# A change to a kernel

A Trainium2 kernel in raw Bass. Each change is traced through the code before it is run; then its result is given, and at the end why.

## The inputs

From the reference program:

~~~python
kernel_name = 'mk_gnn_resnorm_d1_gnn_r32_d9e19a'
~~~

The reference program's inputs, by name, type and shape:

~~~text
x: float32 [3125, 128]
src: int32 [50000]
dst: int32 [50000]
L0_gnn_q1_w: float32 [128, 256]
L0_gnn_q1_b: float32 [256]
L0_gnn_k1_w: float32 [128, 256]
L0_gnn_k1_b: float32 [256]
L0_gnn_v1_w: float32 [128, 256]
L0_gnn_v1_b: float32 [256]
L0_gnn_s1_w: float32 [128, 128]
L0_gnn_s1_b: float32 [128]
L0_gnn_q2_w: float32 [128, 256]
L0_gnn_q2_b: float32 [256]
L0_gnn_k2_w: float32 [128, 256]
L0_gnn_k2_b: float32 [256]
L0_gnn_v2_w: float32 [128, 256]
L0_gnn_v2_b: float32 [256]
L0_gnn_s2_w: float32 [128, 128]
L0_gnn_s2_b: float32 [128]
L0_gnn_lin1_w: float32 [128, 128]
L0_gnn_lin1_b: float32 [128]
L0_gnn_lin2_w: float32 [128, 128]
L0_gnn_lin2_b: float32 [128]
~~~

## The kernel

This version passes the check below. Parts that the changes do not touch are left out, as marked.

~~~python
import concourse.bass as bass
import numpy as np
from concourse import mybir
from concourse.alu_op_type import AluOpType as ALU
from contextlib import ExitStack
P = 128
# ... lines 7 to 21 stand in the diff
GQ = 8
S_SLOTS = 9
DVE_EVERY = 6
TAIL_SLOTS = 24
NB = 3
G = 4
BR = G * HEADS + 2
ENDS = 97
MASK_TILE = 12
# ... lines 31 to 35 left out
C1 = F + 1
CW = HEADS * C1
ROW_SETS = -(-NBLK // G)
BIG = 1e30
# ... lines 40 to 47 stand in the diff
def group(g):
    k = min(G, BINS - g * G)
    return g * G, k, k * P
def program(nc, A, out):
    f32, i32, bf16 = mybir.dt.float32, mybir.dt.int32, mybir.dt.bfloat16
# ... lines 53 to 58 left out
    with ctx:
        def sb(name, shape, dt=f32):
            return ctx.enter_context(nc.sbuf_tensor(name, shape, dt))
        def sem(name):
            return ctx.enter_context(nc.semaphore(name))
        x_rows = sb("x_rows", [P, BINS, F])
# ... lines 65 to 71 stand in the diff
                n = int(np.prod(shape))
                w = n // 2 if dt == bf16 else n
                v = whole[:, used[0]:used[0] + w]
                used[0] += w
                v = v if dt == f32 else v.bitcast(dt)
                if len(shape) == 2:
                    v = v.rearrange("p (a b) -> p a b", a=shape[0])
                if len(shape) == 3:
# ... lines 80 to 86 stand in the diff
        dst_f = tmp([CT, P])
# ... lines 88 to 95 stand in the diff
        wk = tmp([2, HEADS * F])
        wqT = tmp([4, F])
        wkT = tmp([4, C1])
# ... lines 99 to 101 left out
        tmp = lender(table_f[:, MASK_TILE:BINS, :].rearrange("p t c -> p (t c)"))
        dl_r = tmp([NBLK, P])[0:BLK]
        dl_rb = tmp([NBLK, P], bf16)[0:BLK]
        same = tmp([NBLK, P], bf16)[0:BLK]
        firsts = tmp([STEPS])[0:2]
# ... lines 107 to 118 stand in the diff
        stats = tmp([BINS, 6])
        mv = tmp([BINS, 2])
        vare = tmp([BINS])
        std = tmp([BINS])
        rstd = tmp([BINS])
        shift = tmp([BINS])
        prev_i = sb("prev_i", [P, CT], i32)
# ... lines 126 to 144 stand in the diff
        in_first = sb("in_first", [BLK, NBLK, P], bf16)
        first_hot = sb("first_hot", [P, NBLK])
        ident = sb("ident", [P, P])
        ones = sb("ones", [2, P])
        zeros = sb("zeros", [P, CW])
        col_f = sb("col_f", [P, P])
# ... lines 151 to 156 stand in the diff
        bk = sb("bk", [P, 2, HEADS])
        bias_rows = sb("bias_rows", [BR, 2, G * F])
        ratio = sb("ratio", [BR, 2, P])
        qk = sb("qk", [P, 2, CW])
        bias3 = sb("bias3", [65, 2, CW], bf16)
# ... lines 162 to 169 stand in the diff
        a_row = sb("a_row", [BLK, HEADS, P])
        a_end = sb("a_end", [BLK, 4, P])
        m_end = sb("m_end", [BLK, 4])
        run_f = sb("run_f", [2, BLK + 1])
        run_b = sb("run_b", [2, BLK + 1])
        link_m = sb("link_m", [2, 2, BLK])
# ... lines 176 to 188 stand in the diff
        bank_u = [ps[:, i, :] for i in (3, 4, 5)]
        bank_s, bank_r = ps[:, 6, :], ps[:, 7, :]
        bank_x = [ps[:, 0, :], ps[:, 1, :]]
        bank_h1 = ps[:, 2, :]
# ... lines 193 to 203 stand in the diff
        S = {n: sem(n) for n in SEMS}
        got = [sem(f"got{k}") for k in range(GQ)]
# ... lines 206 to 208 left out
        banks = [bank_s, bank_r]
# ... lines 210 to 212 left out
        PREP = 3 + ROW_SETS
        NAMES = [("q1", "q2"), ("k1", "k2"), ("v1", "v2"), ("s1", "s2"), ("lin1", "lin2")]
        AHEAD = {"ACT": 2, "DVE": 3}
        SCAN_LINKS = 9
# ... lines 217 to 223 left out
            return link_
        def rev(t):
# ... lines 226 to 239 stand in the diff
            t = c = 0
            while c < STEPS:
                j = next((j for j in range(NBLK) if 0 <= t - STARTS[j + 1] < S_SLOTS), None)
# ... lines 243 to 253 left out
        for a, _, cs in slots():
# ... lines 255 to 259 left out
        def _(sp):
# ... lines 261 to 269 left out
            sp.wait_ge(S["pads_set"], 3)
            with nc.allow_non_contiguous_dma(reason="one value of each chunk"):
                lastcol = dst_d[0:FULL * P].rearrange("(c e) -> c e", e=P)[:, P - 1:P]
                sp.dma_start(prev_i[1:P, 0:1], lastcol[0:P - 1, :]).then_inc(S["edges_in"], 16)
# ... lines 274 to 288 left out
            for l in range(2):
                for q in range(per_layer):
# ... lines 291 to 297 left out
                    if l == 0 and (q == 0 or w != BLOCK_OF[q * BC - 1] // G):
                        sp.wait_ge(rows_out[w], 16 * len(range(G * w, min(G * (w + 1), NBLK))))
# ... lines 300 to 302 left out
                if l == 0:
                    for g in range(NGR):
                        t0, k, _ = group(g)
# ... lines 306 to 308 left out
            for g in range(NGR):
                t0, k, _ = group(g)
                sp.wait_ge(S["y_ready"], g + 1)
                if t0 + k < BINS:
                    sp.dma_start(out[t0 * P:(t0 + k) * P, :].rearrange("(t p) f -> p t f", p=P),
                                 x_rows[:, t0:t0 + k, :]).then_inc(S["y_out"], 16)
                else:
                    assert k == 1
                    sp.dma_start(out[t0 * P:NODES, :], x_rows[0:NODES - t0 * P, t0, :]).then_inc(S["y_out"], 16)
            sp.wait_ge(S["y_out"], 16 * NGR)
        @block.gpsimd
        def _(pool):
            def iota(t, step, n, base_step):
                return nc.gpsimd.iota(t, [[step, n]], base=0, channel_multiplier=base_step,
                                      allow_small_or_imprecise_dtypes=True)
            nc.gpsimd.memset(src_i[:, CT - 1, :], 0).then_inc(S["src_pad"], 1)
            iota(col_f[:, :], 1, P, 0)
            iota(part_f[:, :], 0, 1, 1).then_inc(S["frame_set"], 1)
            nc.gpsimd.memset(dst_i[:, CT - 1, :], PAD_NODE).then_inc(S["pads_set"], 1)
            nc.gpsimd.memset(prev_i[:, 0:1], 0)
            nc.gpsimd.memset(prev_i[:, 1:CT], PAD_NODE).then_inc(S["pads_set"], 1)
            nc.gpsimd.memset(x_rows[:, BINS - 1, :], 0.0).then_inc(S["pads_set"], 1)
            nc.gpsimd.memset(bias_rows[:, :, :], 0.0).then_inc(S["pads_set"], 1)
            nc.gpsimd.memset(ratio[:, :, :], 1.0)
# ... lines 333 to 342 stand in the diff
                    for k in range(2):
                        pool.wait_ge(h_saved[k], 16 * len(range(k, NGR, 2)))
                    nc.gpsimd.memset(gathered[:, :, F:C1], 1.0).then_inc(S["ones_set"], 1)
                for c in range(CHUNKS):
                    n = l * CHUNKS + c
                    if l == 0 and c in (0, P):
                        pool.wait_ge(S["prep_copied" if c else "src_e_ready"], 1)
                    if c >= RING:
                        pool.wait_ge(S["u_ready"], l * STEPS + c - RING + SPAN + 1)
# ... lines 352 to 358 left out
        def _(act):
            for l in range(2):
                for n, t in enumerate((wq, wk, wv, wskip, wlin)):
                    act.dma_start(t[:, l, :], A[f"L0_gnn_{NAMES[n][l]}_w"][:, :]).then_inc(S["weights_in"], 16)
            act.wait_ge(S["pads_set"], 4)
            with nc.allow_non_contiguous_dma(reason="biases as columns"):
                for l in range(2):
                    def bias(n):
                        return A[f"L0_gnn_{NAMES[n][l]}_b"]
                    for n, t in enumerate((bq, bk)):
                        act.dma_start(t[:, l, :], bias(n).rearrange("(h k) -> k h", h=HEADS)).then_inc(S["weights_in"], 16)
                    for t in range(G):
                        act.dma_start(bias_rows[HEADS * t:HEADS * (t + 1), l, t * F:(t + 1) * F],
                                      bias(2).rearrange("(h k) -> h k", h=HEADS)).then_inc(S["weights_in"], 16)
                    for n in (3, 4):
                        act.dma_start(bias_rows[BR - 5 + n:BR - 4 + n, l, :].rearrange("o (t k) -> o t k", t=G),
                                      bias(n).rearrange("(o a k) -> o a k", o=1, a=1).to_broadcast([1, G, F])
                                      ).then_inc(S["weights_in"], 16)
# ... lines 377 to 385 left out
            for m in range(4):
# ... lines 387 to 389 left out
                nc.scalar.mul(qk_bias[:, l, h * C1:(h + 1) * C1], bank_u[m % 2][:, 256:256 + C1],
                              F ** -0.5).then_inc(S["qk_ready"], 1)
            for g in range(NGR):
                t0, k, w = group(g)
                act.wait_ge(S["x_tp"], g + 1)
                nc.scalar.copy(xT[:, t0 * P:t0 * P + w], bank_x[g % 2][:, 0:w]).then_inc(S["xT_ready"], 1)
            def split(l, k):
                n = l * BINS + k
                if k < BINS:
                    if l == 0 and k == MASK_TILE:
                        act.wait_ge(S["masks_ready"], 1)
                        for w in range(ROW_SETS):
                            act.wait_ge(rows_out[w], 16 * len(range(G * w, min(G * (w + 1), NBLK))))
# ... lines 403 to 406 left out
                    nc.scalar.copy(table[:, k, 0, :], bank_u[n % NB][:, 0:CW]).then_inc(S["part1"], 1)
                if k >= 1:
                    act.wait_ge(S["left_ready"], n)
                    nc.scalar.copy(table[:, k - 1, 1, :], left[:, (n - 1) % 2, :]).then_inc(S["part2"], 1)
            def scan(l, j, piece):
# ... lines 412 to 416 left out
                if piece == 4:
                    act.wait_ge(S["drop_ready"], s + 1)
                    nc.scalar.activation(shrink[:, :], drop[:, 1:2], ACT.Exp,
                                         scale=-1.0).then_inc(S["shrink_ready"], 1)
                if piece == 8:
                    act.wait_ge(S["off_tp"], s + 1)
                    nc.scalar.copy(below[:, j % 2, :, 0:r], bank_s[:, 256:256 + 2 * r].rearrange("p (h e) -> p h e", h=HEADS)
                                   ).then_inc(S["below_ready"], 1)
# ... lines 425 to 431 stand in the diff
                if c == STARTS[j]:
                    act.wait_ge(S["below_ready"], l * NBLK + j + 1)
# ... lines 434 to 436 left out
                    act.wait_ge(S["apart_act"], made(l, c, False))
                if n >= UN:
# ... lines 439 to 445 stand in the diff
                for k in range(T_AHEAD + 1):
                    split(l, k)
                for t, (a, s, cs) in enumerate(slots()):
# ... lines 449 to 452 left out
                    if a is not None and a + T_AHEAD + 1 <= BINS:
                        split(l, a + T_AHEAD + 1)
                    k = None if a is None else a - LATE_MASKS - 2
# ... lines 456 to 462 stand in the diff
                        for k in range(c + AHEAD["ACT"] if c else 0, min(c + AHEAD["ACT"] + 1, STEPS)):
                            if not by_dve[k]:
                                far_apart(l, k)
                        weigh(l, c)
                for g in range(NGR + 3):
                    if g < NGR:
                        t0, k, w = group(g)
                        m = l * NGR + g
                        act.wait_ge(S["uT_tp"], m + 1)
# ... lines 472 to 480 stand in the diff
                        act.wait_ge(S["h_tp"], q + 1)
                        nc.scalar.copy(xT[:, t0 * P:t0 * P + w], bank_b[:, 0:w]).then_inc(S["hT_ready"], 1)
                    if l == 1 and 2 <= g < NGR + 2:
                        t0, k, _ = group(g - 2)
                        act.wait_ge(S["var_ready"], g - 1)
                        nc.scalar.activation(std[:, t0:t0 + k], vare[:, t0:t0 + k], ACT.Sqrt).then_inc(S["std_ready"], 1)
                    if l == 1 and g >= 3:
                        t0, k, _ = group(g - 3)
                        act.wait_ge(S["shift_ready"], g - 2)
                        for t in range(t0, t0 + k):
                            last = nc.scalar.activation(x_rows[:, t, :], x_rows[:, t, :], ACT.Identity,
                                                        scale=rstd[:, t:t + 1], bias=shift[:, t:t + 1])
                        last.then_inc(S["y_ready"], 1)
        @block.tensor
        def _(pe):
            PE = mybir.EngineType.PE
            pe.wait_ge(S["ident_ready"], 1)
            pe.wait_ge(S["src_ready"], 1)
            nc.tensor.transpose(bank_t[0][:, 0:P], src_f[:, 0, :], ident[:, :]).then_inc(S["src_tp"], 1)
            def prepare(r):
# ... lines 501 to 503 left out
                if r == 0:
                    pe.wait_ge(S["src_ready"], 2)
                    for t in range(1, CT):
                        last = nc.tensor.transpose(b[:, t * P:(t + 1) * P], src_f[:, t, :], ident[:, :])
                elif r in (1, PREP - 1):
                    src = ends if r == 1 else dst_f
                    for t in range(CT):
                        last = nc.tensor.matmul(b[0:ENDS if r == 1 else P, 0:STEPS], src[:, t, :], sel[:, t, :],
                                                start=(t == 0), stop=(t == CT - 1))
                else:
                    for j in range(G * (r - 2), min(G * (r - 1), NBLK)):
# ... lines 515 to 521 stand in the diff
                if g >= 2:
                    pe.wait_ge(S["xT_ready"], g - 1)
# ... lines 524 to 527 left out
            pe.wait_ge(S["sel_ready"], 1)
            prepare(1)
            pe.wait_ge(S["src_e_ready"], 1)
            pe.wait_ge(S["weights_in"], 16 * N_WEIGHT_DMA)
            for m in range(4):
                l, h = divmod(m, 2)
                if m >= 2:
                    pe.wait_ge(S["weights_tp_copied"], m - 1)
# ... lines 536 to 541 stand in the diff
                l, h = divmod(m, 2)
                pe.wait_ge(S["weights_tp_copied"], m + 1)
# ... lines 544 to 549 left out
            pe.wait_ge(S["x_in"], 32)
            for g in range(NGR):
                x_tiles(g)
            def late_prepare(a):
# ... lines 554 to 558 left out
                if a == LATE_MASKS:
                    pe.wait_ge(S["prep_copied"], PREP)
                    nc.tensor.matmul(bank_r[:, 0:STEPS], ones[0:1, :], firsts[0:1], start=True, stop=True
                                     ).then_inc(S["first_mm"], 1)
            def make_t(l, k):
# ... lines 564 to 567 left out
                if k % G == 0:
                    pe.wait_ge(S[("xT_ready", "hT_ready")[l]], k // G + 1)
# ... lines 570 to 572 left out
                if n >= NB:
                    pe.wait_ge(S["left_ready"], n - NB + 1)
# ... lines 575 to 577 left out
            def make_skip(l, g):
                t0, k, _ = group(g)
# ... lines 580 to 586 left out
            def step_t(l, t, b):
                n = l * STEPS + t
                if t % BC == 0:
                    pe.wait_ge(S["hot_t_ready"], n // BC + 1)
                if n >= NB:
                    pe.wait_ge(S["alpha_ready"], n - NB + 1)
# ... lines 593 to 597 left out
            def step_u(l, c, slot):
                n = l * STEPS + c
# ... lines 600 to 610 stand in the diff
                    pe.wait_ge(S["alpha_ready"], l * STEPS + STARTS[j + 1])
                    for h in range(HEADS):
                        last = nc.tensor.transpose(bank_s[0:r, h * P:(h + 1) * P], alpha[:, j % 2, h, 0:r], ident[:, :])
# ... lines 614 to 620 left out
                if piece == 4:
                    pe.wait_ge(S["link_m_ready"], s + 1)
                    for n in range(2):
                        last = nc.tensor.transpose(bank_r[0:r, 256 + 2 * n:258 + 2 * n], link_m[:, n, 0:r],
# ... lines 625 to 632 stand in the diff
                    for h in range(HEADS):
                        last = nc.tensor.transpose(bank_s[:, 256 + h * r:256 + (h + 1) * r], a_off[0:r, h, :],
                                                   ident[0:r, 0:r])
                    last.then_inc(S["off_tp"], 1)
            for l in range(2):
# ... lines 638 to 640 left out
                for t, (a, s, cs) in enumerate(slots()):
                    if l == 0:
                        late_prepare(a)
                    if a is not None:
                        if a + T_AHEAD + 2 < BINS:
# ... lines 646 to 656 stand in the diff
                    if s is not None:
                        scan(l, *s)
                    for c in cs:
                        if c == 0:
                            slot = slots_of(PE, 0)
                        elif c % RB == 0:
                            slot = slot_next
# ... lines 664 to 668 left out
                for g in range(NGR + 2):
                    if g < NGR:
                        t0, k, w = group(g)
# ... lines 672 to 674 left out
                        pe.wait_ge(S["un_ready"], m + 1)
                        if g >= 1:
# ... lines 677 to 687 stand in the diff
                        t0, k, w = group(q)
                        m = l * NGR + q
                        if q >= 2:
                            pe.wait_ge(S["rows_read"], m - 1)
                        pe.wait_ge(S["uT0_ready"], m + 1)
                        pe.wait_ge(S["uT1_ready"], m + 1)
# ... lines 694 to 702 left out
                    if l == 0 and g >= 2:
                        q = g - 2
                        t0, k, w = group(q)
# ... lines 706 to 712 left out
        def _(dve):
            DVE = mybir.EngineType.DVE
            V = nc.vector
            step = chain(dve, S["dve_step"])
            dve.wait_ge(S["frame_set"], 1)
            V.tensor_scalar(ident[:, :], col_f[:, :], part_f[:, 0:1], None, ALU.is_equal).then_inc(S["ident_ready"], 1)
            dve.wait_ge(S["src_in"], 16 * 3)
            V.tensor_copy(src_f[:, 0, :], src_i[:, 0, :]).then_inc(S["src_ready"], 1)
            V.tensor_copy(src_f[:, 1:CT, :], src_i[:, 1:CT, :]).then_inc(S["src_ready"], 1)
            dve.wait_ge(S["src_tp"], 1)
            V.tensor_copy(src_e[:, 0:P], bank_t[0][:, 0:P]).then_inc(S["src_e_ready"], 1)
            def copied(r, ins):
                ins.then_inc(S["prep_copied"], 1)
            dve.wait_ge(S["prep_mm"], 1)
            copied(0, V.tensor_copy(src_e[:, P:CT * P], bank_s[:, P:CT * P]))
            dve.wait_ge(S["consts_set"], 1)
            V.memset(dl_r, 0.0)
            step(V.memset(ones_b[:, :], 0.0))
# ... lines 731 to 745 stand in the diff
                                              in1=ring_f[:, 1 + m % 2, :], op0=ALU.is_ge, op1=ALU.add)
                step(last)
# ... lines 748 to 755 left out
            for t in range(CT):
                last = V.scalar_tensor_tensor(out=sel[:, t, :], in0=step_f, scalar=keyprev[:, t:t + 1],
                                              in1=before[:, t, :], op0=ALU.is_gt, op1=ALU.mult)
            last.then_inc(S["sel_ready"], 1)
# ... lines 760 to 783 stand in the diff
                dve.wait_ge(S["qk_mm"], m)
                V.tensor_copy(bq_wide, bq[:, m // 2, m % 2:m % 2 + 1].to_broadcast([P, P])
# ... lines 786 to 794 left out
            def split(l, k):
                n = l * BINS + k
                if k < BINS:
# ... lines 798 to 800 left out
                    V.tensor_tensor(left[:, n % 2, :], bank_u[n % NB][:, 0:CW], table[:, k, 0, :],
                                    ALU.subtract).then_inc(S["left_ready"], 1)
                if k >= 1:
                    dve.wait_ge(S["part2"], n)
                    V.tensor_tensor(table[:, k - 1, 2, :], left[:, (n - 1) % 2, :], table[:, k - 1, 1, :],
                                    ALU.subtract).then_inc(S["part3"], 1)
            def penalty(o, i):
                return V.tensor_scalar(o, i, 1.0, BIG, ALU.subtract, ALU.mult)
            def masks():
# ... lines 810 to 821 left out
                penalty(carry_f[:, :], carry_f[:, :])
                step(penalty(carry_b[:, :], rev(joined)))
# ... lines 824 to 830 stand in the diff
                for w in range(1, ROW_SETS):
                    if a == LATE_ROWS + 2 * w - 1:
# ... lines 833 to 839 stand in the diff
                    masks()
                if a == LATE_MASKS + 1:
                    first_hots()
            def one_hot_t(q):
                dve.wait_ge(dl_in[q % 2], 16 * (q // 2 + 1))
                V.tensor_scalar(hot_t[:, q % 2, :, :].rearrange("p k e -> p (k e)"), dl_bc[:, q % 2, :],
                                part_f[:, 0:1], None, ALU.is_equal).then_inc(S["hot_t_ready"], 1)
# ... lines 847 to 859 left out
                last.then_inc(S["alpha_ready"], 1)
            def far_apart(l, c):
# ... lines 862 to 868 stand in the diff
                dve.wait_ge(S["skip_mm"], l * NGR + g + 1)
                product = bank_x[g % 2][:, 0:w].rearrange("p (t f) -> p t f", t=k)
                if l == 0:
                    V.tensor_copy(skip[:, t0:t0 + k, :], product).then_inc(S["skip_read"], 1)
                else:
                    rows = x_rows[:, t0:t0 + k, :]
                    V.tensor_tensor(rows, rows, product, ALU.add).then_inc(S["skip_read"], 1)
            def step_add(l, c, b):
                n = l * STEPS + c
                if n >= 1:
# ... lines 879 to 885 stand in the diff
                p0, r = STARTS[j], SIZES[j]
                if piece == 1:
# ... lines 888 to 893 left out
                if piece == 3:
# ... lines 895 to 901 left out
                    V.tensor_tensor(link_m[:, 1, 0:r], run_b[:, BLK - r + 1:BLK + 1], linkneg[:, p0 + 1:p0 + r + 1],
                                    ALU.add).then_inc(S["link_m_ready"], 1)
                    ln(V.scalar_tensor_tensor(out=drop[:, 0:1], in0=run_b[:, BLK - r:BLK - r + 1], scalar=run_f[:, 0:1],
                                              in1=run_f[:, 0:1], op0=ALU.max, op1=ALU.subtract))
                    V.tensor_tensor(drop[:, 1:2], drop[:, 0:1], link[:, p0:p0 + 1], ALU.mult).then_inc(S["drop_ready"], 1)
                    ln(V.tensor_copy(run_f[:, 0:1], run_f[:, r:r + 1]))
# ... lines 908 to 916 stand in the diff
                        last = V.tensor_tensor_scan(rev(max_b[0:r, h, :]), seg_b[0:r, j, :], rev(a_row[0:r, h, :]),
                                                    link_c[0:r, 2 + h:3 + h], ALU.add, ALU.max)
                    last.then_inc(S["scan_step"], 1)
                if piece == 6:
                    dve.wait_ge(S["scan_step"], s * SCAN_LINKS + 6)
                    ln(V.tensor_tensor(max_s[0:r, :, :], max_f[0:r, :, :], max_b[0:r, :, :], ALU.max))
                    V.tensor_tensor(a_off[0:r, :, :], a_row[0:r, :, :], max_s[0:r, :, :], ALU.subtract
# ... lines 924 to 930 stand in the diff
                s = l * NBLK + j
# ... lines 932 to 941 stand in the diff
                if l == 1:
                    step(V.memset(run_f[:, 0:1], -BIG))
# ... lines 944 to 948 left out
                for t, (a, s, cs) in enumerate(slots()):
                    if l == 0:
                        late_prepare(a)
                    if a is not None:
# ... lines 953 to 956 left out
                        if a == 0:
                            slot = slots_of(DVE, 0)
                        elif a % RB == 0:
                            slot = slot_next
# ... lines 961 to 965 left out
                    for c in cs:
                        if c == 0:
                            dve.wait_ge(S["acc_clear"], (l + 1) * BINS)
# ... lines 969 to 977 left out
                        if c % RB == RB - LOAD_AHEAD and c + LOAD_AHEAD < STEPS:
                            b_next = bins_of(DVE, c + LOAD_AHEAD)
# ... lines 980 to 984 left out
                dve.wait_ge(S["u_added"], (l + 1) * STEPS)
                dve.wait_ge(S["skip_read"], (l + 1) * NGR)
# ... lines 987 to 993 stand in the diff
                    ln = chain(dve, S["node_step"], 2 * m)
                    ln(V.tensor_scalar(d, sums[:, :, F], 1e-16, float(HEADS), ALU.add, ALU.mult))
# ... lines 996 to 1002 stand in the diff
                        normalise(g + 1)
                    if l == 0 and g < NGR:
                        t0, k, w = group(g)
# ... lines 1006 to 1012 stand in the diff
                        dve.wait_ge(S["projected"], l * NGR + q + 1)
                        if l == 0:
# ... lines 1015 to 1017 left out
                            V.tensor_tensor(h_out[q % 2][:, 0:k, :], skip[:, t0:t0 + k, :],
                                            bank_p[q % 2][:, 0:w].rearrange("p (t f) -> p t f", t=k),
                                            ALU.add).then_inc(S["rows_read"], 1)
                        else:
                            rows = x_rows[:, t0:t0 + k, :]
                            V.tensor_tensor(rows, rows, bank_p[q % 2][:, 0:w].rearrange("p (t f) -> p t f", t=k),
                                            ALU.add).then_inc(S["rows_read"], 1)
# ... lines 1025 to 1031 left out
                            V.tensor_scalar(vare[:, t0:t0 + k], mv[:, t0:t0 + k, 1], EPS_LN, None,
                                            ALU.add).then_inc(S["var_ready"], 1)
                    if l == 1 and g >= 3:
                        t0, k, _ = group(g - 3)
# ... lines 1036 to 1057 left out
~~~

## The check

Each version is built for the chip and then run in the instruction-level simulator with its race detector on. The run must end, and the outputs must be finite and agree with the reference within bounds. A version can fail by a data race, a semaphore race, a deadlock, NaN or inf, wrong values, a read of memory that it has not written, or a refusal by the build. The simulator fills memory that was never written with NaN and refuses most reads of bytes that still belong to an earlier tile. The race detector takes semaphore waits and drains, with what follows from them, as order. Queue order serves between TensorE's matmuls and transposes, except in the row-tile case below; on another engine it does not order a compute instruction's write after an earlier compute instruction's read, whatever the distance. It also counts as data races, when nothing orders them, two engines on one PSUM bank and 32-partition quadrant, reads included; two matmuls from different row tiles of one tiling mode into one bank and quadrant; and two Pool instructions in which different Q7 cores both read or both write the same 16 partitions, the cores being counted from each operand's start partition. A wait on an engine's compute instruction covers its earlier compute instructions. Most reads of SBUF or PSUM bytes last written under another tensor's name are refused, padding included.

## Change 1, to the kernel above

~~~diff
--- before.py
+++ after.py
@@ -7,15 +7,17 @@
 NODES, EDGES, F, HEADS = 3125, 50000, 128, 2
 CHUNKS = -(-EDGES // P)
 BINS = -(-NODES // P)
+HB = P // HEADS
+HBINS = -(-NODES // HB)
 SLOTS = BINS * P
-PAD_NODE = SLOTS - 1
+PAD_NODE = HBINS * HB - 1
 FULL = EDGES // P
 TAIL = EDGES - FULL * P
 CT = -(-CHUNKS // P)
-SIZES = (26, 36, 44) + 4 * (48,) + (44, 40, 34)
+SIZES = (26, 36, 46) + 5 * (50,) + (46, 36)
 STARTS = tuple(int(n) for n in np.cumsum((0,) + SIZES))
 NBLK, BLK, STEPS = len(SIZES), max(SIZES), STARTS[-1]
-RING = 98
+RING = 118
 UN = 4
 RB, LOAD_AHEAD = 8, 4
 BC = 8
@@ -40,8 +42,8 @@
 EPS_LN = 1e-5
 FAR = -1e4
 BLOCK_OF = tuple(j for j in range(NBLK) for _ in range(SIZES[j]))
-assert CHUNKS + BINS - 1 <= STEPS and STEPS % BC == 0 and STEPS % RB == 0
-SPAN = BINS - 1
+assert CHUNKS + HBINS - 1 <= STEPS and STEPS % BC == 0 and STEPS % RB == 0
+SPAN = HBINS - 1
 assert RING > SPAN + max(SIZES) + S_SLOTS + 1 and CHUNKS < 4 * RING
 assert LATE_ROWS + 2 * (ROW_SETS - 1) < LATE_DST and LATE_MASKS + T_AHEAD + 2 <= MASK_TILE
 assert LATE_MASKS + 2 + BINS <= SIZES[0] + S_SLOTS
@@ -65,7 +67,7 @@
         xT = sb("xT", [P, SLOTS])
         gathered = sb("gathered", [P, RING, C1])
         table = sb("table", [P, BINS, 3, CW], bf16)
-        acc = sb("acc", [P, BINS, CW])
+        acc = sb("acc", [P, 2 * BINS, C1])
         def lender(whole):
             used = [0]
             def lend(shape, dt=f32):
@@ -80,7 +82,7 @@
                     v = v.rearrange("p (a b c) -> p a b c", a=shape[0], b=shape[1])
                 return v
             return lend
-        tmp = lender(acc[:, :, :].rearrange("p t c -> p (t c)"))
+        tmp = lender(acc[:, :, :].rearrange("p b c -> p (b c)"))
         src_i = tmp([CT, P], i32)
         dst_i = tmp([CT, P], i32)
         src_f = tmp([CT, P])
@@ -88,8 +90,8 @@
         before = tmp([CT, STEPS])
         sel = tmp([CT, STEPS])
         step_f = tmp([STEPS])
-        step128 = tmp([STEPS])
-        ends = sb("ends", [P, CT, ENDS])
+        step64 = tmp([STEPS])
+        ends = xT[:, 0:CT * ENDS].rearrange("p (t e) -> p t e", t=CT)
         table_f = table[:, :, :, :].rearrange("p t a c -> p t (a c)").bitcast(f32)
         tmp = lender(table_f[:, 0:MASK_TILE, :].rearrange("p t c -> p (t c)"))
         wq = tmp([2, HEADS * F])
@@ -107,12 +109,15 @@
         lasts = tmp([STEPS])[0:2]
         single = tmp([STEPS])[0:2]
         joined = tmp([STEPS])[0:2]
+        odd = tmp([STEPS])[0:1]
+        row64 = tmp([P])[0:1]
         tmp = lender(table_f[:, 0:MASK_TILE, :].rearrange("p t c -> p (t c)"))
         skip = tmp([BINS, F])
         tmp = lender(table_f[:, MASK_TILE:BINS, :].rearrange("p t c -> p (t c)"))
         h_out = [tmp([G, F]) for _ in range(2)]
         tmp = lender(gathered[:, :, :].rearrange("p s c -> p (s c)"))
-        u_n = [tmp([G * HEADS, C1]) for _ in range(2)]
+        u_n = [tmp([G * 2, C1]) for _ in range(2)]
+        has = [tmp([G, HEADS]) for _ in range(2)]
         uT = [tmp([HEADS, G * P]) for _ in range(2)]
         den = tmp([NGR, G * HEADS])
         rden = tmp([NGR, G * HEADS])
@@ -126,19 +131,20 @@
         lastbin_i = sb("lastbin_i", [P, CT], i32)
         prevbin_i = sb("prevbin_i", [P, CT], i32)
         chunk_f = sb("chunk_f", [P, CT])
-        chunk128 = sb("chunk128", [P, CT])
+        chunk64 = sb("chunk64", [P, CT])
         key = sb("key", [P, CT])
         keyprev = sb("keyprev", [P, CT])
-        part128 = sb("part128", [P, 1])
+        part64 = sb("part64", [P, 1])
         src_e = sb("src_e", [P, CT * P], i32)
         ring_f = sb("ring_f", [P, 3, CT])
         ndl_e = sb("ndl_e", [P, STEPS])
         bin_i = sb("bin_i", [1, STEPS], i32)
+        tile_i = sb("tile_i", [1, STEPS], i32)
         slot_i = sb("slot_i", [1, STEPS], i32)
-        link = sb("link", [2, STEPS + 1])
-        linkneg = sb("linkneg", [2, STEPS + 1])
-        carry_f = sb("carry_f", [2, STEPS])
-        carry_b = sb("carry_b", [2, STEPS])
+        link = sb("link", [2, STEPS + 1], bf16)
+        linkneg = sb("linkneg", [2, STEPS + 1], bf16)
+        carry_f = sb("carry_f", [2, STEPS], bf16)
+        carry_b = sb("carry_b", [2, STEPS], bf16)
         seg_f = sb("seg_f", [BLK, NBLK, P], bf16)
         seg_b = sb("seg_b", [BLK, NBLK, P], bf16)
         in_last = sb("in_last", [BLK, NBLK, P], bf16)
@@ -151,6 +157,8 @@
         col_b = sb("col_b", [P, P], bf16)
         ncol_b = sb("ncol_b", [P, P], bf16)
         part_f = sb("part_f", [P, 1])
+        node_f = sb("node_f", [P, 1])
+        head_of = sb("head_of", [2, P])
         wv = sb("wv", [P, 2, HEADS * F])
         wskip = sb("wskip", [P, 2, F])
         bq = sb("bq", [P, 2, HEADS])
@@ -162,8 +170,8 @@
         ones_b = sb("ones_b", [65, P], bf16)
         dl_bc = sb("dl_bc", [P, 2, BC * P], bf16)
         hot_t = sb("hot_t", [P, 2, BC, P], bf16)
-        apart = sb("apart", [P, UN, P], bf16)
-        whot = sb("whot", [P, UN, HEADS, P])
+        apart = sb("apart", [P, UN, HB], bf16)
+        whot = sb("whot", [P, UN, HEADS * HB])
         junk = sb("junk", [P, 2, HEADS, C1])
         alpha = sb("alpha", [P, 2, HEADS, BLK])
         below = sb("below", [P, 2, HEADS, BLK])
@@ -176,13 +184,11 @@
         link_c = sb("link_c", [BLK, 4])
         max_f = sb("max_f", [BLK, HEADS, P])
         max_b = sb("max_b", [BLK, HEADS, P])
-        max_s = sb("max_s", [BLK, HEADS, P])
-        a_off = sb("a_off", [BLK, HEADS, P])
+        max_s, a_off = max_f, max_b
         drop = sb("drop", [2, 2])
         shrink = sb("shrink", [2, 1])
-        shrink_d = sb("shrink_d", [2, 2])
-        shrink_1 = sb("shrink_1", [P, 2])
-        factor = sb("factor", [P, 2])
+        shrink_1 = sb("shrink_1", [P, 1])
+        factor = sb("factor", [P, 1])
         left = sb("left", [P, 2, CW])
         ps = ctx.enter_context(nc.psum_tensor("ps", [P, 8, 512], f32))
         bank_t = [ps[:, i, :] for i in (0, 1, 2)]
@@ -193,11 +199,11 @@
         bank_p = [ps[:, 3, :], ps[:, 4, :]]
         bank_b = ps[:, 5, :]
         bank_w = ps[:, 7, :]
-        SEMS = """src_pad pads_set frame_set consts_set src_in edges_in src_ready src_tp src_e_ready x_in weights_in dve_step ident_ready sel_ready prep_mm
+        SEMS = """src_pad pads_set frame_set consts_set src_in edges_in src_ready src_tp src_e_ready x_in weights_in dve_step ident_ready sel_ready odd_ready prep_mm
         prep_copied rb_ready first_mm masks_ready ones_set weights_tp weights_tp_copied wk_bias
         bq_ready qk_mm qk_ready bias_ready hot_t_ready t_ready alpha_ready apart_act apart_dve whot_ready
         u_ready u_added row_tp row_ready ends_ready m_end_ready m_end_tp link_m_ready link_tp drop_ready
-        shrink_ready shrink_d_ready factor_mm off_ready off_tp below_ready scan_step acc_clear
+        shrink_ready factor_mm off_ready off_tp below_ready scan_step acc_clear
         x_tp xT_ready un_ready node_step uT_tp uT0_ready uT1_ready projected rows_read h_tp hT_ready
         skip_mm skip_read
         t_mm part1 left_ready part2 part3 var_ready std_ready shift_ready y_ready y_out""".split()
@@ -226,14 +232,23 @@
             return t[:, ::-1]
         def bins_of(etype, step):
             _, v = nc.values_load_multi_w_load_instructions(
-                bin_i[0:1, step:step + RB], engines=[etype], min_val=0, max_val=BINS - 1,
-                skip_runtime_bounds_check_because="a step's bin is step - chunk, within 0..24 by the staircase")
+                bin_i[0:1, step:step + RB], engines=[etype], min_val=0, max_val=2 * BINS - 1,
+                skip_runtime_bounds_check_because="a step's half bin is step - chunk, within 0..49 by the staircase")
+            return v
+        def tiles_of(etype, step):
+            _, v = nc.values_load_multi_w_load_instructions(
+                tile_i[0:1, step:step + RB], engines=[etype], min_val=0, max_val=BINS - 1,
+                skip_runtime_bounds_check_because="half of a step's half bin, within 0..24 by the staircase")
             return v
         def slots_of(etype, step):
             _, v = nc.values_load_multi_w_load_instructions(
                 slot_i[0:1, step:step + RB], engines=[etype], min_val=0, max_val=RING - 1,
                 skip_runtime_bounds_check_because="a chunk's slot is its number modulo RING")
             return v
+        def by_half(t):
+            return t.rearrange("p h (i n) -> p i h n", n=HB)
+        def by_head(t):
+            return t.rearrange("p (i h n) -> p i h n", h=HEADS, n=HB)
         def newest(t):
             return min(t, CHUNKS - 1)
         def slots():
@@ -333,10 +348,10 @@
             nc.gpsimd.memset(ends[:, :, :], 0.0)
             nc.gpsimd.memset(zeros[:, :], 0.0)
             iota(chunk_f[:, :], P, CT, 1)
-            iota(chunk128[:, :], P * P, CT, P)
+            iota(chunk64[:, :], HB * P, CT, HB)
             iota(step_f, 1, STEPS, 0)
-            iota(step128, P, STEPS, 0)
-            iota(part128[:, :], 0, 1, P).then_inc(S["consts_set"], 1)
+            iota(step64, HB, STEPS, 0)
+            iota(part64[:, :], 0, 1, HB).then_inc(S["consts_set"], 1)
             nc.gpsimd.memset(gathered[:, :, F:C1], 1.0).then_inc(S["ones_set"], 1)
             for l, rows in enumerate((x_d, h_d)):
                 if l == 1:
@@ -425,7 +440,7 @@
             def far_apart(l, c):
                 if l * STEPS + c >= UN:
                     act.wait_ge(S["whot_ready"], l * STEPS + c - UN + 1)
-                nc.scalar.activation(apart[:, c % UN, :], col_b[:, :], ACT.Square,
+                nc.scalar.activation(apart[:, c % UN, :], col_b[:, 0:HB], ACT.Square,
                                      bias=ndl_e[:, c:c + 1]).then_inc(S["apart_act"], 1)
             def weigh(l, c):
                 n, j = l * STEPS + c, BLOCK_OF[c]
@@ -439,7 +454,7 @@
                     act.wait_ge(S["u_ready"], n - UN + 1)
                 for h in range(HEADS):
                     o = c - STARTS[j]
-                    last = nc.scalar.activation(whot[:, c % UN, h, :], apart[:, c % UN, :], ACT.Exp, scale=FAR,
+                    last = nc.scalar.activation(whot[:, c % UN, h * HB:(h + 1) * HB], apart[:, c % UN, :], ACT.Exp, scale=FAR,
                                                 bias=below[:, j % 2, h, o:o + 1])
                 last.then_inc(S["whot_ready"], 1)
             for l in range(2):
@@ -456,7 +471,7 @@
                     if k is not None and 0 <= k < BINS:
                         if l == 0 and k == 0:
                             act.wait_ge(S["masks_ready"], 1)
-                        nc.scalar.copy(acc[:, k, :], zeros[:, :]).then_inc(S["acc_clear"], 1)
+                        nc.scalar.copy(acc[:, 2 * k:2 * k + 2, :].rearrange("p b c -> p (b c)"), zeros[:, :]).then_inc(S["acc_clear"], 1)
                     if s is not None:
                         scan(l, *s)
                     for c in cs:
@@ -472,9 +487,9 @@
                         if g >= 2:
                             act.wait_ge(S["projected"], m - 1)
                         nc.scalar.copy(ratio[0:k * HEADS, g % 2, :], bank_w[0:k * HEADS, g % 2 * P:(g % 2 + 1) * P])
-                        nc.scalar.copy(uT[g % 2][:, 0, 0:w], bank_x[g % 2][:, 0:w]).then_inc(S["uT0_ready"], 1)
+                        nc.scalar.copy(by_half(uT[g % 2][:, :, 0:k * HB]), by_head(bank_x[g % 2][:, 0:w])).then_inc(S["uT0_ready"], 1)
                         if l == 1:
-                            nc.scalar.copy(uT[g % 2][:, 1, 0:w], bank_h1[:, 0:w]).then_inc(S["uT1_ready"], 1)
+                            nc.scalar.copy(by_half(uT[g % 2][:, :, k * HB:w]), by_head(bank_h1[:, 0:w])).then_inc(S["uT1_ready"], 1)
                     if l == 0 and 2 <= g < NGR + 2:
                         q = g - 2
                         t0, k, w = group(q)
@@ -515,7 +530,9 @@
                         for t in range(CT):
                             last = nc.tensor.matmul(b[0:SIZES[j], (j % G) * P:(j % G + 1) * P],
                                                     sel[:, t, STARTS[j]:STARTS[j + 1]], dst_f[:, t, :],
-                                                    start=(t == 0), stop=(t == CT - 1))
+                                                    start=(t == 0), stop=False)
+                        last = nc.tensor.matmul(b[0:SIZES[j], (j % G) * P:(j % G + 1) * P],
+                                                odd[:, STARTS[j]:STARTS[j + 1]], row64, start=False, stop=True)
                 last.then_inc(S["prep_mm"], 1)
             def x_tiles(g):
                 t0, k, w = group(g)
@@ -536,6 +553,7 @@
                 nc.tensor.transpose(bank_t[m % 2][:, 0:F], wq[:, l, h * F:(h + 1) * F], ident[:, :])
                 nc.tensor.transpose(bank_t[m % 2][:, F:2 * F], wk[:, l, h * F:(h + 1) * F],
                                     ident[:, :]).then_inc(S["weights_tp"], 1)
+            pe.wait_ge(S["odd_ready"], 1)
             prepare(2)
             pe.wait_ge(S["wk_bias"], 1)
             for m in range(4):
@@ -600,11 +618,9 @@
                 if n >= NB:
                     pe.wait_ge(S["u_added"], n - NB + 1)
                 pe.wait_ge(S["whot_ready"], n + 1)
-                for h in range(HEADS):
-                    last = nc.tensor.matmul(bank_u[n % NB][:, h * C1:(h + 1) * C1], whot[:, c % UN, h, :],
-                                            gathered[:, bass.ds(slot, 1), :].rearrange("p o c -> p (o c)"),
-                                            start=True, stop=True)
-                last.then_inc(S["u_ready"], 1)
+                nc.tensor.matmul(bank_u[n % NB][:, 0:C1], whot[:, c % UN, :],
+                                 gathered[:, bass.ds(slot, 1), :].rearrange("p o c -> p (o c)"),
+                                 start=True, stop=True).then_inc(S["u_ready"], 1)
             def scan(l, j, piece):
                 s, r = l * NBLK + j, SIZES[j]
                 if piece == 0:
@@ -625,8 +641,8 @@
                                                    ident[0:2, 0:2])
                     last.then_inc(S["link_tp"], 1)
                 if piece == 6:
-                    pe.wait_ge(S["shrink_d_ready"], s + 1)
-                    nc.tensor.matmul(bank_r[:, 300:302], ones[:, :], shrink_d[:, :],
+                    pe.wait_ge(S["shrink_ready"], s + 1)
+                    nc.tensor.matmul(bank_r[:, 300:301], head_of[:, :], shrink[:, :],
                                      start=True, stop=True).then_inc(S["factor_mm"], 1)
                 if piece == 7:
                     pe.wait_ge(S["off_ready"], s + 1)
@@ -646,11 +662,11 @@
                             make_t(l, a + T_AHEAD + 2)
                         for k in range(a + PE_AHEAD if a else 0, min(a + PE_AHEAD + 1, STEPS)):
                             if k == 0:
-                                b = bins_of(PE, 0)
+                                b = tiles_of(PE, 0)
                             elif k % RB == 0:
                                 b = b_next
                             if k % RB == RB - LOAD_AHEAD and k + LOAD_AHEAD < STEPS:
-                                b_next = bins_of(PE, k + LOAD_AHEAD)
+                                b_next = tiles_of(PE, k + LOAD_AHEAD)
                             if k < BINS:
                                 pe.wait_ge(S["part3"], l * BINS + k + 1)
                             step_t(l, k, b[k % RB])
@@ -677,11 +693,10 @@
                             pe.wait_ge(S["uT0_ready"], m)
                             pe.wait_ge(S["uT1_ready"], m)
                         nc.tensor.transpose(bank_w[0:k * HEADS, g % 2 * P:(g % 2 + 1) * P],
-                                            u_n[g % 2][:, 0:k * HEADS, F], ident[:, :])
-                        for h in range(HEADS):
-                            for t in range(k):
-                                last = nc.tensor.transpose((bank_x[g % 2], bank_h1)[h][:, t * P:(t + 1) * P],
-                                                           u_n[g % 2][:, t * HEADS + h, 0:F], ident[:, :])
+                                            has[g % 2][:, 0:k, :].rearrange("p t h -> p (t h)"), ident[:, :])
+                        for i in range(2 * k):
+                            last = nc.tensor.transpose((bank_x[g % 2], bank_h1)[i // k][:, i % k * P:(i % k + 1) * P],
+                                                       u_n[g % 2][:, i, 0:F], ident[:, :])
                         last.then_inc(S["uT_tp"], 1)
                     if 1 <= g <= NGR:
                         q = g - 1
@@ -731,15 +746,15 @@
             for k in (0, 32, 64):
                 V.memset(ones_b[k:k + 1, :], 1.0)
             dve.wait_ge(S["edges_in"], 16 * N_EDGE_DMA)
-            V.tensor_scalar(lastbin_i[:, :], dst_i[:, :, P - 1], 7, None, ALU.arith_shift_right)
-            V.tensor_scalar(prevbin_i[:, :], prev_i[:, :], 7, None, ALU.arith_shift_right)
+            V.tensor_scalar(lastbin_i[:, :], dst_i[:, :, P - 1], 6, None, ALU.arith_shift_right)
+            V.tensor_scalar(prevbin_i[:, :], prev_i[:, :], 6, None, ALU.arith_shift_right)
             step(V.tensor_scalar(ring_f[:, 0, :], chunk_f[:, :], float(CHUNKS - 1), None, ALU.min))
             V.tensor_scalar(ring_f[:, 1, :], ring_f[:, 0, :], float(RING), None, ALU.is_ge)
             V.tensor_tensor(key[:, :], lastbin_i[:, :], chunk_f[:, :], ALU.add)
             V.scalar_tensor_tensor(out=keyprev[:, :], in0=prevbin_i[:, :], scalar=-1.0, in1=chunk_f[:, :],
                                    op0=ALU.add, op1=ALU.add)
             for t in range(CT):
-                last = V.tensor_scalar(dst_f[:, t, :], dst_i[:, t, :], chunk128[:, t:t + 1], None, ALU.add)
+                last = V.tensor_scalar(dst_f[:, t, :], dst_i[:, t, :], chunk64[:, t:t + 1], None, ALU.add)
             step(last)
             for m in (2, 3):
                 last = V.scalar_tensor_tensor(out=ring_f[:, 2 - m % 2, :], in0=ring_f[:, 0, :], scalar=float(m * RING),
@@ -760,24 +775,31 @@
             V.tensor_copy(col_b[:, :], col_f[:, :])
             V.tensor_scalar(ncol_b[:, :], col_f[:, :], -1.0, None, ALU.mult)
             V.memset(ones[:, :], 1.0)
+            V.memset(row64, float(HB))
+            V.tensor_scalar(head_of[:, :], col_f[0:2, :], float(HB), part_f[0:2, 0:1], ALU.is_ge, ALU.is_equal)
+            step(V.tensor_scalar(node_f[:, :], part_f[:, :], float(HB), -float(HB), ALU.is_ge, ALU.mult))
+            V.tensor_tensor(node_f[:, :], node_f[:, :], part_f[:, :], ALU.add)
             V.memset(run_b[:, :], -BIG)
             V.memset(link[:, :], 0.0)
             V.memset(seg_f[:, :, 0:1], 0.0)
             V.memset(seg_b[:, :, 0:1], 0.0)
+            dve.wait_ge(S["prep_mm"], 2)
+            step(V.tensor_tensor(bin_i[:, :], step_f[0:1], bank_r[64:65, 0:STEPS], ALU.subtract))
+            step(V.tensor_scalar(tile_i[:, :], bin_i[:, :], 1, None, ALU.arith_shift_right))
+            V.scalar_tensor_tensor(out=odd, in0=tile_i[:, :], scalar=-2.0, in1=bin_i[:, :], op0=ALU.mult, op1=ALU.add
+                                   ).then_inc(S["odd_ready"], 1)
             dve.wait_ge(S["weights_in"], 16 * N_WEIGHT_DMA)
             V.tensor_copy(wkT[:, :, F], bk[:, :, :].rearrange("p l h -> p (l h)")).then_inc(S["wk_bias"], 1)
             V.tensor_copy(bq_wide, bq[:, 0, 0:1].to_broadcast([P, P])).then_inc(S["bq_ready"], 1)
-            dve.wait_ge(S["prep_mm"], 2)
-            V.tensor_tensor(bin_i[:, :], step_f[0:1], bank_r[64:65, 0:STEPS], ALU.subtract)
             V.tensor_copy(slot_i[:, :], bank_r[96:97, 0:STEPS])
-            V.tensor_tensor(firsts, bank_r[0:2, 0:STEPS], step128[0:2], ALU.subtract)
-            copied(1, V.tensor_tensor(lasts, bank_r[32:34, 0:STEPS], step128[0:2], ALU.subtract))
+            V.tensor_tensor(firsts, bank_r[0:2, 0:STEPS], step64[0:2], ALU.subtract)
+            copied(1, V.tensor_tensor(lasts, bank_r[32:34, 0:STEPS], step64[0:2], ALU.subtract))
             def row_set(w):
                 dve.wait_ge(S["prep_mm"], w + 3)
                 for j in range(G * w, min(G * (w + 1), NBLK)):
                     last = V.tensor_scalar(dl_r[0:SIZES[j], j, :],
                                            banks[w % 2][0:SIZES[j], (j % G) * P:(j % G + 1) * P],
-                                           part128[0:SIZES[j], 0:1], float(STARTS[j] * P), ALU.subtract, ALU.subtract)
+                                           part64[0:SIZES[j], 0:1], float(STARTS[j] * HB), ALU.subtract, ALU.subtract)
                 copied(2 + w, last)
             row_set(0)
             for m in range(1, 4):
@@ -824,7 +846,7 @@
             def first_hots():
                 dve.wait_ge(S["first_mm"], 1)
                 for j in range(NBLK):
-                    last = V.tensor_scalar(first_hot[:, j:j + 1], bank_r[:, STARTS[j]:STARTS[j] + 1], part_f[:, 0:1], None,
+                    last = V.tensor_scalar(first_hot[:, j:j + 1], bank_r[:, STARTS[j]:STARTS[j] + 1], node_f[:, 0:1], None,
                                            ALU.is_equal)
                 last.then_inc(S["masks_ready"], 1)
             def late_prepare(a):
@@ -833,7 +855,7 @@
                         row_set(w)
                 if a == LATE_DST:
                     dve.wait_ge(S["prep_mm"], PREP)
-                    copied(PREP - 1, V.tensor_tensor(ndl_e[:, :], step128, banks[(PREP - 1) % 2][:, 0:STEPS],
+                    copied(PREP - 1, V.tensor_tensor(ndl_e[:, :], step64, banks[(PREP - 1) % 2][:, 0:STEPS],
                                                      ALU.subtract))
                 if a == LATE_MASKS:
                     dve.wait_ge(S["prep_copied"], PREP)
@@ -862,7 +884,7 @@
                 n = l * STEPS + c
                 if n >= UN:
                     dve.wait_ge(S["whot_ready"], n - UN + 1)
-                V.tensor_scalar(apart[:, c % UN, :], ncol_b[:, :], ndl_e[:, c:c + 1], None,
+                V.tensor_scalar(apart[:, c % UN, :], ncol_b[:, 0:HB], ndl_e[:, c:c + 1], None,
                                 ALU.not_equal).then_inc(S["apart_dve"], 1)
             def read_skip(l, g):
                 t0, k, w = group(g)
@@ -879,7 +901,7 @@
                     dve.wait_ge(S["u_added"], n)
                 dve.wait_ge(S["u_ready"], n + 1)
                 bin_acc = acc[:, bass.ds(b, 1), :].rearrange("p o c -> p (o c)")
-                V.tensor_tensor(bin_acc, bank_u[n % NB][:, 0:CW], bin_acc, ALU.add).then_inc(S["u_added"], 1)
+                V.tensor_tensor(bin_acc, bank_u[n % NB][:, 0:C1], bin_acc, ALU.add).then_inc(S["u_added"], 1)
             def scan(l, j, piece):
                 s = l * NBLK + j
                 ln = chain(dve, S["scan_step"], s * SCAN_LINKS + {1: 0, 3: 1, 5: 4, 6: 6, 7: 7}.get(piece, 0))
@@ -908,9 +930,6 @@
                 if piece == 5:
                     dve.wait_ge(S["link_tp"], s + 1)
                     ln(V.tensor_copy(link_c[0:r, :], bank_r[0:r, 256:260]))
-                    dve.wait_ge(S["shrink_ready"], s + 1)
-                    V.tensor_scalar(shrink_d[:, :], ident[0:2, 0:2], shrink[:, 0:1], None,
-                                    ALU.mult).then_inc(S["shrink_d_ready"], 1)
                     for h in range(HEADS):
                         V.tensor_tensor_scan(max_f[0:r, h, :], seg_f[0:r, j, :], a_row[0:r, h, :],
                                              link_c[0:r, h:h + 1], ALU.add, ALU.max)
@@ -924,7 +943,7 @@
                                     ).then_inc(S["off_ready"], 1)
                 if piece == 7:
                     dve.wait_ge(S["factor_mm"], s + 1)
-                    ln(V.tensor_scalar(shrink_1[:, :], bank_r[:, 300:302], 1.0, None, ALU.subtract))
+                    ln(V.tensor_scalar(shrink_1[:, :], bank_r[:, 300:301], 1.0, None, ALU.subtract))
                     V.tensor_scalar(factor[:, :], shrink_1[:, :], first_hot[:, j:j + 1], 1.0,
                                     ALU.mult, ALU.add).then_inc(S["scan_step"], 1)
             def rescale(l, j, b):
@@ -932,10 +951,8 @@
                 dve.wait_ge(S["scan_step"], (s + 1) * SCAN_LINKS)
                 if s > 0:
                     dve.wait_ge(S["u_added"], l * STEPS + STARTS[j])
-                for h in range(HEADS):
-                    o = acc[:, bass.ds(b, 1), h * C1:(h + 1) * C1].rearrange("p o c -> p (o c)")
-                    last = V.tensor_scalar(o, o, factor[:, h:h + 1], None, ALU.mult)
-                last.then_inc(S["ends_ready"], 1)
+                o = acc[:, bass.ds(b, 1), :].rearrange("p o c -> p (o c)")
+                V.tensor_scalar(o, o, factor[:, 0:1], None, ALU.mult).then_inc(S["ends_ready"], 1)
                 dve.wait_ge(S["ends_ready"], s + 1)
             step(V.memset(run_f[:, 0:1], -BIG))
             for l in range(2):
@@ -987,7 +1004,7 @@
                 def normalise(g):
                     t0, k, _ = group(g)
                     m = l * NGR + g
-                    sums = acc[:, t0:t0 + k, :].rearrange("p t (h c) -> p (t h) c", h=HEADS)
+                    sums = acc[:, 2 * t0:2 * (t0 + k), :]
                     d, r = den[:, g, 0:2 * k], rden[:, g, 0:2 * k]
                     if g >= 2:
                         dve.wait_ge(S["uT_tp"], m - 1)
@@ -996,7 +1013,14 @@
                     ln(V.reciprocal(r, d))
                     V.tensor_tensor(u_n[g % 2][:, 0:2 * k, :], sums,
                                     r.rearrange("p (t o) -> p t o", o=1).to_broadcast([P, 2 * k, C1]),
-                                    ALU.mult).then_inc(S["un_ready"], 1)
+                                    ALU.mult)
+                    for i in range(2):
+                        part = slice(i * HB, (i + 1) * HB)
+                        weight = sums[part, i:2 * k:2, F].rearrange("p (t o) -> p t o", o=1)
+                        share = r[part, i:2 * k:2].rearrange("p (t o) -> p t o", o=1)
+                        last = V.tensor_tensor(has[g % 2][part, 0:k, :], weight.to_broadcast([HB, k, HEADS]),
+                                               share.to_broadcast([HB, k, HEADS]), ALU.mult)
+                    last.then_inc(S["un_ready"], 1)
                 normalise(0)
                 for g in range(NGR + 3):
                     if g + 1 < NGR:
@@ -1006,7 +1030,7 @@
                         dve.wait_ge(S["uT_tp"], l * NGR + g + 1)
                         if g >= 2:
                             dve.wait_ge(S["projected"], l * NGR + g - 1)
-                        V.tensor_copy(uT[g % 2][:, 1, 0:w], bank_h1[:, 0:w]).then_inc(S["uT1_ready"], 1)
+                        V.tensor_copy(by_half(uT[g % 2][:, :, k * HB:w]), by_head(bank_h1[:, 0:w])).then_inc(S["uT1_ready"], 1)
                     if 2 <= g < NGR + 2:
                         q = g - 2
                         t0, k, w = group(q)
~~~

### Trace

1. The hunks in order:
 - Constants: HB=64, HBINS=49, PAD_NODE=3135, new SIZES, STEPS=440, BLK=50, RING=118, SPAN=48.
 - `acc` is now [P, 50, 129]; the lender over `acc` holds `step64`; `ends` becomes a view of `xT`.
 - `odd` and `row64` are lent from `table`, `has` from `gathered`.
 - `chunk64`, `part64`, `tile_i`, `node_f`, `head_of` are new; `link`, `linkneg`, `carry_f` and `carry_b` go to bf16.
 - `apart` and `whot` shrink; `max_s, a_off = max_f, max_b`; `shrink_d` goes; `factor` is one column.
 - Semaphores: `odd_ready` is added, `shrink_d_ready` removed.
 - `bins_of` and `tiles_of`, pool iotas, ACT `far_apart`/`weigh`/acc clear/uT copies.
 - PE: `odd` matmul in the row sets, one matmul per step, piece 6 waits `shrink_ready`, tiles for step_t, `has` transpose.
 - DVE: shift by 6, `node_f`, `odd`, `ndl_e`, piece 5 without `shrink_d`, piece 7, `rescale`, `normalise`, uT1 copy.

2. Constants. SIZES sum: 26+36+46+250+46+36 = 440, ten blocks. CHUNKS=391 and 391+48=439 <= 440; 440 is a multiple of 8. RING: 118 > 48+50+9+1 = 108, and 391 < 472. The asserts hold.

3. Does the `acc` lender still fit? 50*129 = 6450 words. It lends 4*512 = 2048, `before` and `sel` 2*1760 = 3520, `step_f` and `step64` 880: 6448. It fits by two words.
 The second table lender holds 13*387 = 5031 words: 1280+640+640, five rows of 440 (2200), 128, in total 4888. It fits.

4. Does `ends` in `xT` collide with the x tiles? CT*ENDS = 388 of 3200 columns. PE reads `ends` in `prepare(1)`, ahead of `x_tiles(g)`. ACT writes `xT` only after `act.wait_ge(S["x_tp"], g + 1)`, which covers the earlier PE reads. The tensor name is the same. Closed by that wait.

5. Index arithmetic. `dst_f` = dst + 64*chunk; subtracting 64*step leaves dst - 64*bin. The row set adds 64*odd through `row64`, which gives the position in the 128-node tile, as `hot_t` needs. `odd` = bin - 2*(bin>>1).
 DVE writes `row64` and then `odd`, and PE waits `odd_ready` before `prepare(2)`. DVE's own wait there is `prep_mm` 2, from `prepare(1)`, which is earlier on PE. No cycle in the printed lines.
 `ndl_e` uses `step64`, so `apart` over 64 columns is the half-bin position. `node_f` is p minus 64 for p >= 64, with a `step` between its two instructions. For node 100: half bin 1, n=36, tile 0, position 100. Consistent.

6. Accumulation. `whot` column h*64+n makes `acc[h*64+n, bin, :]` head h of node bin*64+n. In `normalise`, `has[part i]` reads `sums[part, i:2*k:2, F]`: partition i*64+n, half bin 2t+i, so node i*64+n of tile t. Broadcasting over heads is right because each share is 0.5 or 0.
 `r` is read after the `ln` on the reciprocal. `un_ready` sits on the last instruction and covers `u_n`. Rewriting `has` at g>=2 waits `uT_tp` m-1, which covers the transposes of g-2. The last group, k=1, reads half bins 48 and 49, both cleared.

7. uT layout. PE puts half bin i into bank_x for i<k and bank_h1 for i>=k. `by_head` and `by_half` both give p,i,h,n, so uT column i*64+n is the node. PE waits both uT0 and uT1 before projecting. Values agree.

8. Aliases. `max_s` over `max_f` is elementwise in place; `a_off` over `max_b` follows an `ln`. The next block's scans write both after waiting `link_tp`, which PE raises after its piece 7, and that piece had waited `off_ready`. Closed by `dve.wait_ge(S["link_tp"], s + 1)`.
 bf16 masks hold 0, 1 and about -1e30, harmless at that precision.

9. Removed `shrink_d` block. The waits that go are DVE's `shrink_ready` and PE's `shrink_d_ready`. First the SBUF side. ACT rewrites `shrink` for s+1 after `drop_ready`, which DVE raises after its piece 7 waited `factor_mm`. DVE rewrites `drop` after the same `factor_mm`, which follows PE's `shrink_ready` wait. Both are ordered. `head_of` is written during DVE's preparation, long before.

10. Now the PSUM side. PE piece 6 writes `bank_r[:, 300:301]` on all 128 partitions. DVE piece 5 reads `bank_r[0:r, 256:260]` after `link_tp`. Is that read ordered before the matmul?
 Before the change PE waited `shrink_d_ready`, raised by a DVE instruction after `ln(V.tensor_copy(link_c[0:r, :], bank_r[0:r, 256:260]))`, so the read was covered. Now PE waits `pe.wait_ge(S["shrink_ready"], s + 1)`. ACT raises that after `drop_ready`, which DVE raises in piece 3. That covers only DVE work up to piece 3, not piece 5. The two accesses touch the same bank and quadrants 0 and 1 (r=36 to 50) from two engines.

11. Could another PE wait between pieces 4 and 6 restore the order? `step_t` waits `alpha_ready` at n-NB+1, so at piece 6's slot it covers alpha a+PE_AHEAD-3. PE_AHEAD is left out, so a middle block is undecided by that path.
 The last block decides it: STARTS[10]=440, so piece 4 falls on slot 444, piece 5 on 445 and piece 6 on 446. All are past the 440 steps of `a`, so no `step_t` is issued there.
 `step_u` remains. On PE the scan precedes the `cs` of its slot, so the latest before piece 6 is the last c of slot 445, waiting `u_added` n-2, which covers step c-3. That step follows piece 5 on DVE only if slot 445 holds several steps. The rule that fills `cs` is left out, but block 8's 46 steps have the slots from about 413 on, so three or four in one slot is unlikely.
 `whot_ready` comes through ACT's `weigh`, whose DVE input is `apart`, made three steps ahead, so it reaches no further. PE piece 7's `off_ready` comes after the matmul. Nothing printed closes the pair.

12. Consequence. The Trainium skill's PSUM page says a TensorE write and a VectorE read on one bank and quadrant at once raise a collision, disjoint columns included, and that guarding must be by bank and quadrant rather than by address. Column 300 being away from 256:260 therefore does not help. In the next block the order is regained, since PE's later bank_r writes follow DVE waits.

13. Remaining: `rescale` scales all of a half bin by one per-partition factor, and `head_of` gives partition p the shrink of head p//64. Correct. Net SBUF growth is a few KiB and the full total cannot be formed.

14. Weighing. Layout, values and aliases agree. The fault met first is the lost order between DVE's `link_c` read of bank_r and PE's factor matmul into bank_r, left when `shrink_d_ready` was dropped. Forecast: a data race reported on that PSUM bank; the reservation is the unseen slot schedule.

Verdict before the run: it fails with a data race (chance of passing: 20 in 100).

### Result

The version failed with a data race.

~~~text
PsumBankConflict: PSUM bank conflict (core 0): PE WRITE(ps) and the earlier DVE READ(ps) both use PSUM bank 7, partitions 0-31, and nothing orders them: the earlier instruction is DVE instruction #229 and engine PE is only synchronized with DVE instructions through #226.
Prior Instruction I-42322 : DVE TensorCopy wait:S[link_tp]>=1 out=[dt.float32@link_c_set:[[4, 26], [1, 4]]] in=[dt.float32@ps_set+3840:[[4096, 26], [1, 4]]]  update:S[scan_step]++1
Current Instruction I-10514 :  PE Matmult wait:S[shrink_ready]>=1 out=[dt.float32@ps_set+3884:[[4096, 128], [1, 1]]] in=[dt.float32@shrink_set:[[1, 2], [1, 1]], dt.float32@head_of_set:[[128, 2], [1, 128]]] start_tensor_calc=True stop_tensor_calc=True tile_size=(32, 128) tile_position=(0, 0)  update:S[factor_mm]++1
~~~

## Trying a fix

Steps 10 and 11 found this fault. DVE #229 is block 0's `link_c` copy from column 256 (3840) of bank 7; PE's matmul writes column 300 (3884) after `shrink_ready`, and PE is synchronized with DVE only through #226. The copy raises `scan_step` to `s * SCAN_LINKS + 5`; PE has to wait for that count.

~~~diff
--- before.py
+++ after.py
@@ -643,4 +643,5 @@
                 if piece == 6:
                     pe.wait_ge(S["shrink_ready"], s + 1)
+                    pe.wait_ge(S["scan_step"], s * SCAN_LINKS + 5)
                     nc.tensor.matmul(bank_r[:, 300:301], head_of[:, :], shrink[:, :],
                                      start=True, stop=True).then_inc(S["factor_mm"], 1)
~~~

Piece 5 starts its chain at 4, so its first link gives 5, in every block and both layers. The later `scan_step` increments follow on DVE after the chain's wait, so the count is likely free of a semaphore race. DVE piece 5 needs only `link_tp` from PE's earlier piece 4, so no cycle appears. No memory is added. The remaining risk is a fault in the half-bin accumulation or normalisation that the early stop hid. Chance of passing: 77 in 100.

The patched version passed the check.

The run bears out that the added wait cures the fault: by the printed chain offsets `s * SCAN_LINKS + 5` ends at piece 5's copy, in both layers, and no second fault showed in the simulator; the patched version was not run on a chip. The change is kept whole. That no later `scan_step` increment races rested on `chain`, whose lines are left out.

## Why change 1 failed

The Trainium skill's PSUM page decides: two engines on one bank must be ordered per bank and 32-partition quadrant, disjoint columns included, and the check enforces it. Before the change, PE's wait on `shrink_d_ready` protected these lines, since DVE raised it after the `link_c` copy.

By that page, if the accesses overlap in time on a chip, PSUM_COLLISION is raised and the read mostly returns wrong data.

The trace in hindsight. The forecast of a data race was right, and step 10 decided it.

One detail of step 10 is false: "quadrants 0 and 1 (r=36 to 50)". SIZES starts with 26, so r runs from 26 to 50, and block 0, the one reported, reads quadrant 0 only.

Step 11 rested on left-out lines (`PE_AHEAD`, the rule for `cs`) and on "four in one slot is unlikely". It left the middle blocks open and argued from the last block. The message settles block 0 and does not speak of later blocks; the patched version's wait serves every block.

The sums in steps 2 and 3 recount correctly: 440 steps, 6448 of 6450 words, 4888 of 5031.

To carry over. When a change removes an intermediate instruction and its semaphore, list every earlier access on that engine that the old wait also covered, and check PSUM pairs by bank and quadrant rather than by column.
